# A change to a kernel

A Trainium2 kernel in raw Bass. Each change is traced through the code before it is run; then its result is given, and at the end why.

## The inputs

From the reference program:

~~~python
kernel_name = 'mk_decoder_postln_d1_seqx_r4_18b121'
~~~

The reference program's inputs, by name, type and shape:

~~~text
x: float32 [8, 112, 256]
ctx_1024: float32 [8, 375, 256]
mask_Bx1x1xS2_ff0: float32 [8, 1, 1, 375]
L0_attn_W1: float32 [256, 256]
L0_attn_b1: float32 [256]
L0_attn_W2: float32 [256, 256]
L0_attn_b2: float32 [256]
L0_attn_W3: float32 [256, 256]
L0_attn_b3: float32 [256]
L0_attn_W4: float32 [256, 256]
L0_attn_b4: float32 [256]
L0_xattn_cq_w: float32 [256, 256]
L0_xattn_cq_b: float32 [256]
L0_xattn_ck_w: float32 [256, 256]
L0_xattn_ck_b: float32 [256]
L0_xattn_cv_w: float32 [256, 256]
L0_xattn_cv_b: float32 [256]
L0_xattn_co_w: float32 [256, 256]
L0_xattn_co_b: float32 [256]
L0_xattn_co_g: float32 [256]
L0_xattn_co_be: float32 [256]
L0_xattn_sq_w: float32 [256, 256]
L0_xattn_sq_b: float32 [256]
L0_xattn_sk_w: float32 [256, 256]
L0_xattn_sk_b: float32 [256]
L0_xattn_sv_w: float32 [256, 256]
L0_xattn_sv_b: float32 [256]
L0_xattn_so_w: float32 [256, 256]
L0_xattn_so_b: float32 [256]
L0_xattn_so_g: float32 [256]
L0_xattn_so_be: float32 [256]
L0_xattn_fi_w: float32 [256, 1024]
L0_xattn_fi_b: float32 [1024]
L0_xattn_fo_w: float32 [1024, 256]
L0_xattn_fo_b: float32 [256]
L0_xattn_fo_g: float32 [256]
L0_xattn_fo_be: float32 [256]
L0_ffn_centroids: float32 [8, 256]
L0_ffn_gamma: float32 [8, 256]
L0_ffn_beta: float32 [8, 256]
L0_ffn_W1: float32 [8, 1024, 256]
L0_ffn_b1: float32 [8, 1024]
L0_ffn_W2: float32 [8, 256, 1024]
L0_ffn_b2: float32 [8, 256]
~~~

## The kernel

This version passes the check below. Parts that the changes do not touch are left out, as marked.

~~~python
import numpy as np
import concourse.bass as bass
from concourse import mybir
from contextlib import ExitStack, nullcontext
F32 = mybir.dt.float32
I32 = mybir.dt.int32
U32 = mybir.dt.uint32
ALU = mybir.AluOpType
ACT = mybir.ActivationFunctionType
AX = mybir.AxisListType
B, S, D, KX = 8, 112, 256, 375
H, HD = 16, 16
F, E = 1024, 8
C = D // 128
FC = F // 128
FEED = [((0, 1), 34), ((2, 3), 39), ((4, 5), 45), ((6,), 48), ((7,), 52)]
FN = max(len(batches) for batches, _ in FEED) * S
KP, KC = 125, 3
HG = 4
NG = H // HG
GROUPS = B * NG
HB = 128 // HD
VW = D + HD
EXTRA = (B * S - 1) // 128
TILES = E + EXTRA
XW = D + 4
ALPHA, TOKEN, MEAN, RSTD = range(D, XW)
NR = 6
RS, RP, RO = 4, 2, 2
EPS = 1e-5
FAR = 4096.0
COLS = dict(b1=0, b2=2, b3=4, cqb=6, ckb=8, cvb=10, sqb=12, skb=14, svb=16, fib=18, cog=26, cobe=28,
            sog=30, sobe=32, gamma=34, beta=50, moeb1=66, cent=130)
NCOLS = 146
ROWS = ["b4", "cob", "cog", "cobe", "sob", "sog", "sobe", "fob", "fog", "fobe"]
WEIGHTS = ["W1", "W2", "W3", "W4", "cq", "ck", "cv", "co", "sq", "sk", "sv", "so"]
def steps():
    ticks = {}
    def at(t, stage, i, rank):
        ticks.setdefault(t, []).append((rank, stage, i))
    for u in range(B):
        a = u if u < 4 else 4 * u - 9
        for rank, (stage, lag) in enumerate((("aqk", -9), ("av", -9), ("as", -8), ("at", -7), ("apv", -6), ("ay", -5),
                                             ("ab", -4), ("ax", -3))):
            at(a + lag, stage, u, 10 + rank)
        c = NG * u
        at(-4 if u == 0 else c - 2, "ckv", u, 30)
        for rank, (stage, i, lag) in enumerate((("cq", u, -2), ("cqb", C * u, -1), ("cqb", C * u + 1, 0),
                                                ("cob", u, 6), ("cot", u, 7), ("cy", u, 8), ("cb", u, 9), ("cx", u, 10),
                                                ("sqk", u, 11), ("sv", u, 11), ("sqb", C * u, 12), ("sqb", C * u + 1, 13),
                                                ("sob", u, 19), ("sot", u, 20), ("sy", u, 21), ("sb", u, 22), ("sx", u, 23))):
            at(c + lag, stage, i, 31 + rank)
        for g in range(NG):
            n = c + g
            for rank, (stage, lag) in enumerate((("cs", 0), ("ct", 1), ("ss", 13), ("cpv", 2), ("st", 14), ("spv", 15))):
                at(n + lag, stage, n, rank)
    for q, (batches, start) in enumerate(FEED):
        for f in range(FC):
            at(start, "f1", q * FC + f, 60 + f)
        for j, u in enumerate(batches):
            for rank, (stage, lag) in enumerate((("f2", 1), ("zf", 2), ("zb", 3), ("zn", 4), ("zx", 4), ("sc", 5), ("rk", 6))):
                at(start + lag + j, stage, u, 70 + rank)
    return [(stage, i) for t in sorted(ticks) for _, stage, i in sorted(ticks[t])]
STEPS = steps()
PLACE = {stage: n for n, stage in enumerate(STEPS)}
def number(increments):
    count, before = 0, {}
    for stage in STEPS:
        if stage[0] in increments:
            before[stage] = count
            count += increments[stage[0]]
    return before, count
OUT, N_OUT = number(dict(aqk=2 * C, av=1, apv=1, ay=1, ax=1, ckv=C + KC, cq=C, cpv=1, cob=1, cot=1, cy=1, cx=1,
                         sqk=2 * C, sv=1, spv=1, sob=1, sot=1, sy=1, sx=1, f2=1, zx=1, sc=1, rk=1))
SCORE, N_SCORE = number({"as": 1, "cs": HG, "ss": 1, "f1": 1})
PT, N_PT = number({"at": 1, "ct": KC, "st": 1})
OPENED, N_NORM = number(dict(ay=1, cy=1, sy=1, f2=1, zf=1))
FINISHED, _ = number(dict(ab=1, cb=1, sb=1, zf=1, zb=1))
FINISHES = dict(ay="ab", cy="cb", sy="sb", f2="zf", zf="zb")
PROBS, _ = number({"as": 1, "cs": HG, "ss": HG})
MASKED, _ = number({"cs": HG})
NEGMAX, _ = number({"as": 1, "ss": 1})
NORMED, _ = number({"at": 1})
SPREAD, _ = number({"cqb": 1, "sqb": 1})
RESID, _ = number(dict(ab=1, cb=1, sb=1))
HIDDEN, _ = number({"f1": 1})
KEPT, _ = number({"cq": 1})
def decoder_layer(nc, xT, xrow, ctxT, mask, weights, fi, fo, cols, rows, b2rows, moe, x_slots, x_more, out):
    ctx = ExitStack()
    with ctx:
        def sb(name, shape, dt=F32):
            return ctx.enter_context(nc.sbuf_tensor(name, shape, dt))
        def sem(name):
            return ctx.enter_context(nc.semaphore(name))
        MOE_WORDS = E * 2 * C * F
        ARENA = 48834
        arena = sb("arena", [128, ARENA])
        top = [0]
        def take(words):
            top[0] += words
            assert top[0] <= ARENA, top
            return arena[:, top[0] - words:top[0]]
        def ring(words, shape, n=2):
            names, sizes = shape
            return take(n * words).rearrange(f"p (r {' '.join(names)}) -> p r {' '.join(names)}", r=n, **dict(zip(names, sizes)))
        rows_T = (("c", "s"), (C, S))
        wA = take(4 * C * D).rearrange("p (w c n) -> p w c n", w=4, c=C)
        xT_sb = take(B * C * S).rearrange("p (b c s) -> p b c s", b=B, c=C)
        QTa, KTa, OTa = ring(C * S, rows_T), ring(C * S, rows_T), ring(C * S, rows_T)
        va = take(4 * D).rearrange("p (u v) -> p u v", u=4)
        probsA = take(2 * S).rearrange("p (r s) -> p r s", r=2)
        probsTA = take(2 * S).rearrange("p (r s) -> p r s", r=2)
        first_end = top[0]
        wC = take(4 * C * D).rearrange("p (w c n) -> p w c n", w=4, c=C)
        x1T = ring(C * S, rows_T, 4)
        QTc, OTc = ring(C * S, rows_T, 1), ring(C * S, rows_T, 1)
        keysT = take(2 * C * KX).rearrange("p (r c k) -> p r c k", r=2, c=C)
        context = take(2 * C * KX).rearrange("p (r c k) -> p r c k", r=2, c=C)
        values = take(2 * KC * VW).rearrange("p (r k v) -> p r k v", r=2, k=KC)
        masks = take(2 * KX).rearrange("p (r k) -> p r k", r=2)
        qheadsC = take(C * HB * S).rearrange("p (c h s) -> p c h s", c=C, h=HB)
        probsC = take(2 * HG * KX).rearrange("p (r k) -> p r k", r=2 * HG)
        probsTC = take(2 * KC * HG * S).rearrange("p (r k n) -> p r k n", r=2, k=KC)
        headsTC = take(2 * NG * S).rearrange("p (r g s) -> p r g s", r=2, g=NG)
        headsC = take(D)
        cross_end = top[0]
        wS = take(4 * C * D).rearrange("p (w c n) -> p w c n", w=4, c=C)
        x2T = ring(C * S, rows_T)
        QTs, KTs, OTs = ring(C * S, rows_T, 1), ring(C * S, rows_T), ring(C * S, rows_T, 1)
        vrows = take(2 * VW).rearrange("p (u v) -> p u v", u=2)
        qheadsS = take(C * HB * S).rearrange("p (c h s) -> p c h s", c=C, h=HB)
        probsS = take(2 * HG * S).rearrange("p (r k) -> p r k", r=2 * HG)
        probsTS = take(2 * HG * S).rearrange("p (r k n) -> p r k n", r=2, k=1)
        headsTS = take(2 * NG * S).rearrange("p (r g s) -> p r g s", r=2, g=NG)
        headsS = take(D)
        take(max(0, MOE_WORDS - top[0]))
        self_end = top[0]
        fi_sb = take(C * F).rearrange("p (c f) -> p c f", c=C)
        resid = take(B * D).rearrange("p (u d) -> p u d", u=B)
        ybuf = take(NR * D).rearrange("p (r d) -> p r d", r=NR)
        x3T = take(C * B * S).rearrange("p (c n) -> p c n", c=C)
        x5T = ring(C * S, rows_T)
        hiddenT = take(2 * FC * FN).rearrange("p (r f n) -> p r f n", r=2, f=FC)
        zero = arena[:, top[0] - XW:top[0]]
        fo_sb = take(FC * D).rearrange("p (f d) -> p f d", f=FC)
        spread = take(len(ROWS) * D).rearrange("p (r d) -> p r d", r=len(ROWS))
        R = {name: spread[0:S, i] for i, name in enumerate(ROWS)}
        W = {name: (wA, wC, wS)[i // 4][:, i % 4] for i, name in enumerate(WEIGHTS)}
        moe_w = arena[:, 0:MOE_WORDS].rearrange("p (e w) -> p e w", e=E)
        words = MOE_WORDS // E
        assert first_end >= words and cross_end >= 5 * words and self_end >= MOE_WORDS and E * D <= C * F, (first_end, cross_end, self_end)
        late = [MOE_WORDS]
        def take_late(words):
            late[0] += words
            assert late[0] <= ARENA
            return arena[:, late[0] - words:late[0]]
        b2_sb = take_late(E * D).rearrange("p (e d) -> p e d", e=E)
        xs = take_late(4 * XW).rearrange("p (r d) -> p r d", r=4)
        xsn = take_late(2 * D).rearrange("p (r d) -> p r d", r=2)
        xsT = take_late(2 * C * 128).rearrange("p (r c s) -> p r c s", r=2, c=C)
        hid = take_late(F).rearrange("p (h f) -> p h f", h=2)
        hidT = take_late(2 * F).rearrange("p (r f s) -> p r f s", r=2, f=FC)
        yrow = take_late(2 * D).rearrange("p (r d) -> p r d", r=2)
        ys = take_late(2 * D).rearrange("p (r d) -> p r d", r=2)
        xrows = sb("xrows", [128, B, XW])
        x1 = xrows[:, :, 0:D]
        consts = sb("consts", [128, NCOLS])
        ident = sb("ident", [128, 128])
        qmask = sb("qmask", [128, HB])
        negmax = {k: sb("negmax" + k, [128, B, h]) for k, h in (("a", 1), ("c", H), ("s", H))}
        sums = {k: sb("sums" + k, [128, B, h]) for k, h in (("a", 1), ("c", H), ("s", H))}
        recips = {k: sb("recips" + k, [128, B, h]) for k, h in (("a", 1), ("c", H), ("s", H))}
        stats = sb("stats", [128, NR, 6])
        stats5 = sb("stats5", [128, 6])
        meanvar = sb("meanvar", [128, NR, 2])
        vareps = sb("vareps", [128, NR, 1])
        rstd = sb("rstd", [128, NR, 1])
        scal = sb("scal", [128, 3])
        lower = sb("lower", [S, S])
        ones = sb("ones", [S, 128])
        rev = sb("rev", [128, E])
        token = sb("token", [128, B])
        first = sb("first", [128, B])
        best = sb("best", [128, B])
        ex = sb("ex", [128, B])
        marked = sb("marked", [128, E])
        onehot = sb("onehot", [128, B, E])
        chosen = sb("chosen", [128, B, E])
        ranked_for = sb("ranked_for", [128, E])
        rank = sb("rank", [128, B])
        ebase = sb("ebase", [128, B])
        spare = sb("spare", [128, 2, B])
        past = sb("past", [128, B])
        slotf = sb("slotf", [128, B])
        token_slot = sb("token_slot", [128, B], U32)
        token_slot2 = sb("token_slot2", [128, B], U32)
        thr = sb("thr", [128, E, EXTRA])
        over = sb("over", [128, E, EXTRA])
        nmore = sb("nmore", [128, E])
        ends = sb("ends", [128, E])
        base = sb("base", [128, E])
        rt = sb("rt", [128, B, E])
        tidx = sb("tidx", [128, EXTRA, E - 1])
        tge = sb("tge", [128, EXTRA, E - 1])
        tilef = sb("tilef", [128, EXTRA])
        tile_expert = sb("tile_expert", [128, EXTRA + 1], I32)
        tile_token = sb("tile_token", [128, TILES], U32)
        bank = [ctx.enter_context(nc.psum_tensor(f"bank{i}", [128, 512], F32)) for i in range(8)]
        score_bank, pt_bank, out_bank = bank[0:RS], bank[RS:RS + RP], bank[RS + RP:]
        def col(name, i=0, p=128):
            return consts[0:p, COLS[name] + i:COLS[name] + i + 1]
        w_first, w_second, w_cross, w_self, w_ffn = sem("w_first"), sem("w_second"), sem("w_cross"), sem("w_self"), sem("w_ffn")
        consts_in, rows_in, x_early_in, x_late_in, xrow_in, zero_in, moe_b2_in = [sem(n) for n in (
            "consts_in", "rows_in", "x_early_in", "x_late_in", "xrow_in", "zero_in", "moe_b2_in")]
        ctx_in, mask_in = (sem("ctx_in0"), sem("ctx_in1")), (sem("mask_in0"), sem("mask_in1"))
        setup, setup_dve, pool_setup, biases_added = sem("setup"), sem("setup_dve"), sem("pool_setup"), sem("biases_added")
        (out_full, out_free, score_full, pt_full, pt_free, scores_masked, negmax_ready, probs_ready, probs_normed,
         qheads_ready, stats_ready, vareps_ready, rstd_ready, norm_done, resid_ready, x1_biased, hidden_ready,
         dve_chain, pool_chain) = [sem(n) for n in (
            "out_full out_free score_full pt_full pt_free scores_masked negmax_ready probs_ready probs_normed "
            "qheads_ready stats_ready vareps_ready rstd_ready norm_done resid_ready x1_biased hidden_ready "
            "dve_chain pool_chain").split()]
        (e_chain, x5_stats, x5_vareps, x5_rstd, best_ready, exped, alphaed, picked, placed, scattered, totals, more_placed,
         more_scattered, moe_in0, t_normed, t_xT_full, t_xT_ready, t_rows_full, t_rows_copied, t_hid_full, t_hid_ready,
         t_y_full, t_y_added, t_stats, t_rstd, t_y_ready, y_sent) = [sem(n) for n in (
            "e_chain x5_stats x5_vareps x5_rstd best_ready exped alphaed picked placed scattered totals more_placed "
            "more_scattered moe_in0 t_normed t_xT_full t_xT_ready t_rows_full t_rows_copied t_hid_full t_hid_ready "
            "t_y_full t_y_added t_stats t_rstd t_y_ready y_sent").split()]
# ... lines 229 to 236 left out
        def group(n):
            u, g = divmod(n, NG)
            return u, g, g * HG // HB, (g * HG) % HB
        def further_tiles(engine, experts=True):
            engine.wait_ge(more_placed, 3)
            loaded = [engine.value_load(tile_expert[0:1, c:c + 1], min_val=0, max_val=E - 1)
                      for c in (*range(EXTRA if experts else 0), EXTRA)]
            return loaded[-1], loaded[:-1]
        def when_used(engine, used, j):
            return engine.If(used > j - E) if j >= E else nullcontext()
# ... lines 247 to 286 left out
        def _(pe):
            mm = nc.tensor.matmul
            def out_slot(n):
                if n >= RO:
                    pe.wait_ge(out_free, n - RO + 1)
                return out_bank[n % RO]
            def score_slot(n):
                if n >= RS:
                    pe.wait_ge(*score_release[n - RS])
                return score_bank[n % RS]
            def pt_slot(n):
                if n >= RP:
                    pe.wait_ge(pt_free, n - RP + 1)
                return pt_bank[n % RP]
            def project_T(slot, w, m, src, n=S):
                dst = out_slot(slot)
                for k in range(C):
                    last = mm(dst[:, 0:n], w[:, k, m * 128:(m + 1) * 128], src[:, k], start=k == 0, stop=k == C - 1)
                last.then_inc(out_full, 1)
            def project_rows(slot, src, w, rows=S):
                dst = out_slot(slot)
                for k in range(C):
                    last = mm(dst[0:rows, 0:D], src[:, k], w[:, k], start=k == 0, stop=k == C - 1)
                last.then_inc(out_full, 1)
            def transposed_rows(slot, src):
                dst = out_slot(slot)
                for m in range(C):
                    last = nc.tensor.transpose(dst[:, m * S:(m + 1) * S], src[:, m * 128:(m + 1) * 128], ident[0:S, 0:S])
                last.then_inc(out_full, 1)
# ... lines 316 to 483 left out
                        if j < E:
                            for f in range(FC):
                                for c in range(C):
                                    last = mm(bank[2 * (j % 2) + f // 4][:, f % 4 * 128:(f % 4 + 1) * 128],
                                              w1[:, c, f * 128:(f + 1) * 128], xsT[:, j % 2, c], start=c == 0, stop=c == C - 1)
                                if f % 4 == 3:
                                    last.then_inc(t_hid_full, 1)
                        else:
                            for half in range(2):
                                for c in range(C):
                                    last = mm(bank[2 * (j % 2) + half][:, :], xsT[:, j % 2, c], w1[:, c, half * 512:(half + 1) * 512],
                                              start=c == 0, stop=c == C - 1)
                                last.then_inc(t_rows_full, 1)
                j = t - 1
                if 0 <= j < TILES:
                    with when_used(pe, used, j):
                        pe.wait_ge(t_hid_ready, 2 * (j + 1))
                        if j == 1:
                            pe.wait_ge(more_placed, 1)
                        if j >= 2:
                            pe.wait_ge(t_y_added, j - 1)
                        w2 = moe_w[:, bass.ds(expert[j], 1), C * F:].rearrange("p e (f d) -> p (e f) d", f=FC)
                        for f in range(FC):
                            last = mm(bank[6 + j % 2][:, 0:D], hidT[:, j % 2, f], w2[:, f], start=f == 0, stop=f == FC - 1)
                        last.then_inc(t_y_full, 1)
                j = t
                if E <= j < TILES:
                    with when_used(pe, used, j):
                        for half in range(2):
                            pe.wait_ge(t_rows_copied, 2 * (j - E) + half + 1)
                            for f in range(4):
                                last = nc.tensor.transpose(bank[2 * (j % 2) + half][:, f * 128:(f + 1) * 128],
                                                           hid[:, half, f * 128:(f + 1) * 128], ident[:, :])
                            last.then_inc(t_hid_full, 1)
        @block.vector
        def _(dve):
            v = nc.vector
            chain = [0]
            def link(ins):
                chain[0] += 1
                ins.then_inc(dve_chain, 1)
            def linked():
                dve.wait_ge(dve_chain, chain[0])
            dve.wait_ge(setup, 1)
            v.reduce_sum(qmask[:, :], ident[:, :].rearrange("p (h d) -> p h d", d=HD), axis=AX.X).then_inc(setup_dve, 1)
            dve.wait_ge(setup_dve, 1)
            v.tensor_scalar(qmask[:, :], qmask[:, :], 1.0 / HD ** 0.5, None, ALU.mult).then_inc(setup_dve, 1)
            dve.wait_ge(setup, 6)
            dve.wait_ge(consts_in, 16)
            def full(n):
                dve.wait_ge(out_full, n + 1)
                return out_bank[n % RO]
            def open_norm(stage, i):
                k = OPENED[stage, i]
                if k >= NR:
                    was, wi = next(s for s, n in OPENED.items() if n == k - NR)
                    dve.wait_ge(norm_done, FINISHED[FINISHES[was], wi] + 1)
                    if was in ("cy", "sy"):
                        dve.wait_ge(out_full, OUT[was[0] + "x", wi] + 1)
                        dve.wait_ge(resid_ready, B + RESID[was[0] + "b", wi] + 1)
                return k
            def take_stats(k):
                v.bn_stats(stats[0:S, k % NR], ybuf[0:S, k % NR]).then_inc(dve_chain, 1)
                chain[0] += 1
                linked()
                v.bn_aggr(meanvar[0:S, k % NR], stats[0:S, k % NR]).then_inc(stats_ready, 1)
            for stage, i in STEPS:
                kind, slot = stage[0], OUT.get((stage, i))
                if stage in ("aqk", "sqk"):
                    q, kk, bq, bk = (QTa, KTa, "b1", "b2") if kind == "a" else (QTs, KTs, "sqb", "skb")
                    for n, (dst, bias) in enumerate(((q, bq), (kk, bk))):
                        for m in range(C):
                            src = full(slot + n * C + m)
                            if kind == "a" and n == 0:
                                v.tensor_scalar(dst[:, i % 2, m], src[:, 0:S], col(bias, m), 1.0 / D ** 0.5, ALU.add, ALU.mult)\
                                    .then_inc(out_free, 1)
                            else:
                                v.tensor_scalar(dst[:, i % 2 if dst is not QTs else 0, m], src[:, 0:S], col(bias, m), None, ALU.add).then_inc(out_free, 1)
                elif stage in ("av", "sv"):
                    src = full(slot)
                    dst = va[0:S, i % 4] if kind == "a" else vrows[0:S, i % 2, 0:D]
                    v.tensor_copy(dst, src[0:S, 0:D]).then_inc(out_free, 1)
                elif stage == "as":
                    s = SCORE[stage, i]
                    dve.wait_ge(score_full, s + 1)
                    v.tensor_reduce(negmax["a"][0:S, i], score_bank[s % RS][0:S, 0:S], AX.X, ALU.max, negate=True)\
                        .then_inc(negmax_ready, 1)
                elif stage == "at":
                    dve.wait_ge(probs_ready, PROBS["as", i] + 1)
                    link(v.reciprocal(recips["a"][0:S, i], sums["a"][0:S, i]))
                    linked()
                    v.tensor_scalar(probsA[0:S, i % 2], probsA[0:S, i % 2], recips["a"][0:S, i], None, ALU.mult)\
                        .then_inc(probs_normed, 1)
                elif stage in ("apv", "cot", "sot"):
                    src = full(slot)
                    dst, bias = {"a": (OTa, "b3"), "c": (OTc, "cvb"), "s": (OTs, "svb")}[kind]
                    r = i % 2 if kind == "a" else 0
                    v.tensor_scalar(dst[:, r, 0], src[:, 0:S], col(bias, 0), None, ALU.add)
                    v.tensor_scalar(dst[:, r, 1], src[:, S:2 * S], col(bias, 1), None, ALU.add).then_inc(out_free, 1)
                elif stage in ("ay", "cy", "sy", "f2"):
                    k = open_norm(stage, i)
                    src = full(slot)
                    made = {"ay": lambda: i, "cy": lambda: B + RESID["ab", i], "sy": lambda: B + RESID["cb", i],
                            "f2": lambda: B + RESID["sb", i]}[stage]()
                    dve.wait_ge(resid_ready, made + 1)
                    v.tensor_tensor(ybuf[0:S, k % NR], src[0:S, 0:D], resid[0:S, i], ALU.add).then_inc(out_free, 1)
                    dve.wait_ge(out_free, slot + 1)
                    take_stats(k)
                elif stage in ("ab", "cb", "sb", "zb"):
                    k = OPENED[{"a": "ay", "c": "cy", "s": "sy", "z": "zf"}[kind], i]
                    dve.wait_ge(rstd_ready, k + 1)
                    dst = x1[0:S, i] if kind in "az" else ybuf[0:S, k % NR]
                    v.tensor_scalar(dst, ybuf[0:S, k % NR], meanvar[0:S, k % NR, 0:1], rstd[0:S, k % NR], ALU.subtract, ALU.mult)\
                        .then_inc(norm_done, 1)
                elif stage in ("ax", "zx"):
                    src = full(slot)
                    dst = x1T[:, i % 4] if kind == "a" else x5T[:, i % 2]
                    v.tensor_copy(dst, src[:, 0:2 * S].rearrange("p (c s) -> p c s", c=C)).then_inc(out_free, 1)
                elif stage in ("cx", "sx"):
                    src = full(slot)
                    gain, shift = ("cog", "cobe") if kind == "c" else ("sog", "sobe")
                    for c in range(C):
                        dst = x2T[:, i % 2, c] if kind == "c" else x3T[:, c, i * S:(i + 1) * S]
                        last = v.tensor_scalar(dst, src[:, c * S:(c + 1) * S], col(gain, c), col(shift, c), ALU.mult, ALU.add)
                    last.then_inc(out_free, 1)
                elif stage == "ckv":
                    for m in range(C):
                        src = full(slot + m)
                        v.tensor_scalar(keysT[:, i % 2, m], src[:, 0:KX], col("ckb", m), None, ALU.add).then_inc(out_free, 1)
                    for c in range(KC):
                        src = full(slot + C + c)
                        v.tensor_copy(values[0:KP, i % 2, c, 0:D], src[0:KP, 0:D]).then_inc(out_free, 1)
                elif stage == "cq":
                    for m in range(C):
                        src = full(slot + m)
                        v.tensor_scalar(QTc[:, 0, m], src[:, 0:S], col("cqb", m), None, ALU.add).then_inc(out_free, 1)
                elif stage in ("cqb", "sqb"):
                    u, m = divmod(i, C)
                    dve.wait_ge(out_free, OUT["cq", u] + C if kind == "c" else OUT["sqk", u] + C)
                    if u >= 1:
                        n = NG * (u - 1) + NG // C * (m + 1) - 1
                        dve.wait_ge(score_full, SCORE[kind + "s", n] + (HG if kind == "c" else 1))
                    q, dst = (QTc, qheadsC) if kind == "c" else (QTs, qheadsS)
                    v.tensor_tensor(dst[:, m], q[:, 0, m:m + 1].to_broadcast([128, HB, S]),
                                    qmask[:, :].unsqueeze(2).to_broadcast([128, HB, S]), ALU.mult).then_inc(qheads_ready, 1)
                elif stage == "cs":
                    u, g, m, h = group(i)
                    if g == 0:
                        dve.wait_ge(mask_in[u % 2], 16 * (u // 2 + 1))
                    if i >= 2:
                        dve.wait_ge(pt_full, PT["ct", i - 2] + KC)
                    for j in range(HG):
                        s = SCORE[stage, i] + j
                        dve.wait_ge(score_full, s + 1)
                        v.tensor_tensor_reduce(out=probsC[0:S, (i % 2) * HG + j], in0=score_bank[s % RS][0:S, 0:KX], in1=masks[0:S, u % 2],
                                               scale=-1.0, scalar=3.0e38, op0=ALU.add, op1=ALU.min,
                                               accum_out=negmax["c"][0:S, u, g * HG + j:g * HG + j + 1]).then_inc(scores_masked, 1)
                elif stage == "ss":
                    u, g, m, h = group(i)
                    s = SCORE[stage, i]
                    dve.wait_ge(score_full, s + 1)
                    v.tensor_reduce(negmax["s"][0:S, u, g * HG:(g + 1) * HG],
                                    score_bank[s % RS][0:S, 0:HG * S].rearrange("p (j s) -> p j s", j=HG), AX.X, ALU.max,
                                    negate=True).then_inc(negmax_ready, 1)
                elif stage in ("cpv", "spv"):
                    u, g = divmod(i, NG)
                    src = full(slot)
                    v.tensor_copy((headsTC if kind == "c" else headsTS)[:, u % 2, g], src[:, 0:S]).then_inc(out_free, 1)
                elif stage in ("cob", "sob"):
                    src = full(slot)
                    dve.wait_ge(probs_ready, PROBS[kind + "s", NG * i + NG - 1] + HG)
                    link(v.reciprocal(recips[kind][0:S, i], sums[kind][0:S, i]))
                    linked()
                    v.tensor_tensor((headsC if kind == "c" else headsS)[0:S].rearrange("p (h d) -> p h d", d=HD),
                                    src[0:S, :].rearrange("p (h d) -> p h d", d=2 * HD)[:, :, 0:HD],
                                    recips[kind][0:S, i].unsqueeze(2).to_broadcast([S, H, HD]), ALU.mult).then_inc(out_free, 1)
                elif stage == "zf":
                    kf = OPENED["f2", i]
                    dve.wait_ge(rstd_ready, kf + 1)
                    k = open_norm(stage, i)
                    link(v.scalar_tensor_tensor(ybuf[0:S, kf % NR], ybuf[0:S, kf % NR], meanvar[0:S, kf % NR, 0:1], R["fog"],
                                                ALU.subtract, ALU.mult))
                    linked()
                    dve.wait_ge(x1_biased, KEPT["cq", i] + 1)
                    v.scalar_tensor_tensor(ybuf[0:S, k % NR], ybuf[0:S, kf % NR], rstd[0:S, kf % NR], x1[0:S, i],
                                           ALU.mult, ALU.add).then_inc(norm_done, 1)
                    dve.wait_ge(norm_done, FINISHED[stage, i] + 1)
                    take_stats(k)
                elif stage == "zn":
                    dve.wait_ge(norm_done, FINISHED["zb", i] + 1)
                    link(v.bn_stats(stats5[0:S], x1[0:S, i]))
                    linked()
                    v.bn_aggr(xrows[0:S, i, MEAN:MEAN + 2], stats5[0:S]).then_inc(x5_stats, 1)
                elif stage == "sc":
                    src = full(slot)
                    if i == 0:
                        dve.wait_ge(setup, 18)
                    v.tensor_reduce(best[0:S, i:i + 1], src[0:S, 0:E], AX.X, ALU.max).then_inc(best_ready, 1)
                    dve.wait_ge(best_ready, i + 1)
                    v.scalar_tensor_tensor(marked[0:S], src[0:S, 0:E], best[0:S, i:i + 1], rev[0:S], ALU.is_equal, ALU.mult)\
                        .then_inc(out_free, 1)
                    dve.wait_ge(out_free, slot + 1)
                    link(v.tensor_reduce(first[0:S, i:i + 1], marked[0:S], AX.X, ALU.max))
                    linked()
                    link(v.tensor_scalar(onehot[0:S, i], marked[0:S], first[0:S, i:i + 1], None, ALU.is_equal))
                    linked()
                    if i:
                        v.tensor_tensor(chosen[0:S, i], chosen[0:S, i - 1], onehot[0:S, i], ALU.add).then_inc(picked, 1)
                    else:
                        v.tensor_copy(chosen[0:S, i], onehot[0:S, i]).then_inc(picked, 1)
                    link(v.tensor_scalar(ebase[0:S, i:i + 1], first[0:S, i:i + 1], -128.0, 128.0 * E, ALU.mult, ALU.add))
                    dve.wait_ge(exped, i + 1)
                    link(v.tensor_scalar(ex[0:S, i:i + 1], ex[0:S, i:i + 1], 1.0, 2.0, ALU.add, ALU.mult))
                    linked()
                    v.reciprocal(xrows[0:S, i, ALPHA:ALPHA + 1], ex[0:S, i:i + 1]).then_inc(alphaed, 1)
                elif stage == "rk":
                    src = full(slot)
                    v.tensor_tensor_reduce(out=ranked_for[0:S], in0=src[0:S, 0:E], in1=onehot[0:S, i], scale=1.0, scalar=0.0,
                                           op0=ALU.mult, op1=ALU.add, accum_out=rank[0:S, i:i + 1]).then_inc(out_free, 1)
                    dve.wait_ge(out_free, slot + 1)
                    link(v.tensor_scalar(past[0:S, i:i + 1], rank[0:S, i:i + 1], 127.5, FAR, ALU.is_gt, ALU.mult))
                    linked()
                    link(v.scalar_tensor_tensor(slotf[0:S, i:i + 1], rank[0:S, i:i + 1], ebase[0:S, i:i + 1], past[0:S, i:i + 1],
                                                ALU.add, ALU.max))
                    linked()
                    v.tensor_scalar(token_slot[0:S, i:i + 1], slotf[0:S, i:i + 1], spare[0:S, 0, i:i + 1], None, ALU.min).then_inc(placed, 1)
            dve.wait_ge(out_free, N_OUT)
            def place_rest():
                ec = [0]
                def elink(ins):
                    ec[0] += 1
                    ins.then_inc(e_chain, 1)
                    dve.wait_ge(e_chain, ec[0])
                dve.wait_ge(totals, 1)
                v.tensor_tensor(over[:, :, :], bank[7][:, 0:E].unsqueeze(2).to_broadcast([128, E, EXTRA]), thr[:, :, :], ALU.is_gt)\
                    .then_inc(more_placed, 1)
                dve.wait_ge(more_placed, 1)
                elink(v.reduce_sum(nmore[:, :], over[:, :, :], axis=AX.X))
                elink(v.tensor_copy(ends[:, 0:1], nmore[:, 0:1]))
                for e in range(1, E):
                    elink(v.tensor_tensor(ends[:, e:e + 1], ends[:, e - 1:e], nmore[:, e:e + 1], ALU.add))
                elink(v.tensor_tensor(base[:, :], ends[:, :], nmore[:, :], ALU.subtract))
                elink(v.tensor_scalar(base[:, :], base[:, :], 128.0, -128.0, ALU.mult, ALU.add))
                elink(v.tensor_tensor(rt[0:S], onehot[0:S], base[0:S].unsqueeze(1).to_broadcast([S, B, E]), ALU.mult))
                elink(v.reduce_sum(slotf[0:S], rt[0:S], axis=AX.X))
                elink(v.tensor_tensor(slotf[0:S], slotf[0:S], rank[0:S], ALU.add))
                elink(v.tensor_scalar(past[0:S], rank[0:S], 127.5, FAR, ALU.is_lt, ALU.mult))
                elink(v.tensor_tensor(slotf[0:S], slotf[0:S], past[0:S], ALU.max))
                v.tensor_tensor(token_slot2[0:S], slotf[0:S], spare[0:S, 1], ALU.min).then_inc(more_placed, 1)
                elink(v.tensor_tensor(tge[:, :, :], tidx[:, :, :], ends[:, 0:E - 1].unsqueeze(1).to_broadcast([128, EXTRA, E - 1]),
                                      ALU.is_ge))
                elink(v.reduce_sum(tilef[:, :], tge[:, :, :], axis=AX.X))
                v.tensor_copy(tile_expert[:, EXTRA:], ends[:, E - 1:])
                v.tensor_copy(tile_expert[:, 0:EXTRA], tilef[:, :]).then_inc(more_placed, 1)
            expert = list(range(E))
            def normalise_tile(j):
                dve.wait_ge(tile_in[j % 4], 16 * (j // 4 + 1))
                x = xs[:, j % 4]
                if j >= 2:
                    dve.wait_ge(t_xT_full, j - 1)
                v.tensor_scalar(xsn[:, j % 2], x[:, 0:D], x[:, MEAN:MEAN + 1], x[:, RSTD:RSTD + 1], ALU.subtract, ALU.mult)\
                    .then_inc(t_normed, 1)
                v.tensor_copy(tile_token[:, j:j + 1], x[:, TOKEN:TOKEN + 1])
            def gain_tile(j):
                dve.wait_ge(t_xT_full, j + 1)
                if j >= 2:
                    dve.wait_ge(*((t_hid_full, 2 * (j - 1)) if j - 2 < E else (t_rows_full, 2 * (j - 1 - E))))
                for c in range(C):
                    g = consts[:, bass.ds(expert[j] * C + COLS["gamma"] + c, 1)]
                    b = consts[:, bass.ds(expert[j] * C + COLS["beta"] + c, 1)]
                    last = v.tensor_scalar(xsT[:, j % 2, c], bank[4 + j % 2][:, c * 128:(c + 1) * 128], g, b, ALU.mult, ALU.add)
                last.then_inc(t_xT_ready, 1)
            def add_tile(j):
                if j == 0:
                    dve.wait_ge(moe_b2_in, 16)
                if j >= 2:
                    dve.wait_ge(t_y_ready, j - 1)
                dve.wait_ge(t_y_full, j + 1)
                v.tensor_tensor(yrow[:, j % 2], bank[6 + j % 2][:, 0:D],
                                b2_sb[:, bass.ds(expert[j], 1)].rearrange("p e d -> p (e d)"), ALU.add).then_inc(t_y_added, 1)
                dve.wait_ge(t_y_added, j + 1)
                link(v.scalar_tensor_tensor(yrow[:, j % 2], yrow[:, j % 2], xs[:, j % 4, ALPHA:ALPHA + 1], xs[:, j % 4, 0:D],
                                            ALU.mult, ALU.add))
                linked()
                link(v.bn_stats(stats[:, j % NR], yrow[:, j % 2]))
                linked()
                v.bn_aggr(meanvar[:, j % NR], stats[:, j % NR]).then_inc(t_stats, 1)
            def finish_tile(j):
                dve.wait_ge(t_rstd, j + 1)
                if j >= 2:
                    dve.wait_ge(y_sent, 16 * (j - 1))
                v.tensor_scalar(ys[:, j % 2], yrow[:, j % 2], meanvar[:, j % NR, 0:1], rstd[:, j % NR], ALU.subtract, ALU.mult)\
                    .then_inc(t_y_ready, 1)
            normalise_tile(0)
            normalise_tile(1)
            used = None
            for t in range(-1, TILES + 2):
                for j, step in ((t + 1, gain_tile), (t + 2 if t >= 0 else -1, normalise_tile), (t - 1, add_tile), (t - 2, finish_tile)):
                    if 0 <= j < TILES:
                        with when_used(dve, used, j):
                            step(j)
                if t == 0:
                    place_rest()
                    used, more = further_tiles(dve)
                    expert += more
        @block.scalar
        def _(act):
            a = nc.scalar
            act.wait_ge(w_first, 16)
            act.dma_start(wC, weights[:, 4:8]).then_inc(w_cross, 16)
            act.dma_start(spread[0:S].rearrange("p r d -> p (r d)"), rows.to_broadcast([S, len(ROWS) * D])).then_inc(rows_in, 16)
            act.dma_start(wS, weights[:, 8:12]).then_inc(w_self, 16)
            act.dma_start(fi_sb, fi).then_inc(w_ffn, 16)
            act.dma_start(fo_sb, fo).then_inc(w_ffn, 16)
            act.wait_ge(consts_in, 16)
            for stage, i in STEPS:
                kind = stage[0]
                if stage == "as":
                    if i >= 2:
                        act.wait_ge(pt_full, PT["at", i - 2] + 1)
                    act.wait_ge(negmax_ready, NEGMAX[stage, i] + 1)
                    a.activation(probsA[0:S, i % 2], score_bank[SCORE[stage, i] % RS][0:S, 0:S], ACT.Exp,
                                 bias=negmax["a"][0:S, i], accum_out=sums["a"][0:S, i]).then_inc(probs_ready, 1)
                elif stage == "at":
                    if i >= 2:
                        act.wait_ge(out_full, OUT["apv", i - 2] + 1)
                    act.wait_ge(pt_full, PT[stage, i] + 1)
                    a.activation(probsTA[0:S, i % 2], pt_bank[PT[stage, i] % RP][0:S, 0:S], ACT.Copy).then_inc(pt_free, 1)
                elif stage in ("cs", "ss"):
                    u, g, m, h = group(i)
                    if stage == "ss":
                        if i >= 2:
                            act.wait_ge(pt_full, PT["st", i - 2] + 1)
                        act.wait_ge(negmax_ready, NEGMAX[stage, i] + 1)
                    for j in range(HG):
                        at = g * HG + j
                        if stage == "cs":
                            act.wait_ge(scores_masked, MASKED[stage, i] + j + 1)
                            src = dst = probsC[0:S, (i % 2) * HG + j]
                        else:
                            src, dst = score_bank[SCORE[stage, i] % RS][0:S, j * S:(j + 1) * S], probsS[0:S, (i % 2) * HG + j]
                        a.activation(dst, src, ACT.Exp, bias=negmax[kind][0:S, u, at:at + 1], scale=-1.0 if kind == "c" else 1.0,
                                     accum_out=sums[kind][0:S, u, at:at + 1]).then_inc(probs_ready, 1)
                elif stage in ("ct", "st"):
                    kc, kp, probsT = (KC, KP, probsTC) if kind == "c" else (1, S, probsTS)
                    if i >= 2:
                        act.wait_ge(out_full, OUT[kind + "pv", i - 2] + 1)
                    for c in range(kc):
                        act.wait_ge(pt_full, PT[stage, i] + c + 1)
                        a.activation(probsT[0:kp, i % 2, c], pt_bank[(PT[stage, i] + c) % RP][0:kp, 0:HG * S], ACT.Copy)\
                            .then_inc(pt_free, 1)
                elif stage == "f1":
                    q, f = divmod(i, FC)
                    if f == 0 and q == 0:
                        act.wait_ge(zero_in, 16 * TILES)
                    elif f == 0 and q >= 2:
                        act.wait_ge(out_full, OUT["f2", FEED[q - 2][0][-1]] + 1)
                    n = len(FEED[q][0]) * S
                    act.wait_ge(score_full, SCORE[stage, i] + 1)
                    a.activation(hiddenT[:, q % 2, f, 0:n], score_bank[SCORE[stage, i] % RS][:, 0:n], ACT.Gelu, bias=col("fib", f))\
                        .then_inc(hidden_ready, 1)
                elif stage == "sc":
                    act.wait_ge(best_ready, i + 1)
                    a.activation(ex[0:S, i:i + 1], best[0:S, i:i + 1], ACT.Exp, scale=-1.0).then_inc(exped, 1)
            expert, used = list(range(E)), None
            for j in range(TILES):
                if j == E:
                    used, more = further_tiles(act)
                    expert += more
                with when_used(act, used, j):
                    if j >= E:
                        for half in range(2):
                            act.wait_ge(t_rows_full, 2 * (j - E) + half + 1)
                            if j > E:
                                act.wait_ge(t_hid_full, 2 * (j - 1) + half + 1)
                            a.activation(hid[:, half], bank[2 * (j % 2) + half][:, :], ACT.Copy).then_inc(t_rows_copied, 1)
                    if j >= 2:
                        act.wait_ge(t_y_full, j - 1)
                    for half in range(2):
                        act.wait_ge(t_hid_full, 2 * j + half + 1)
                        for f in range(4):
# ... lines 865 to 869 left out
        def _(pool):
# ... lines 871 to 911 left out
            def inverse_deviation(k, rows, stats_sem, ready_sem, n, eps=0):
                pool.wait_ge(stats_sem, n + 1)
                g.tensor_tensor(vareps[0:rows, k % NR], meanvar[0:rows, k % NR, 1:2], scal[0:rows, eps:eps + 1], ALU.add).then_inc(vareps_ready, 1)
                vareps_count[0] += 1
                pool.wait_ge(vareps_ready, vareps_count[0])
                g.tensor_tensor(rstd[0:rows, k % NR], vareps[0:rows, k % NR], scal[0:rows, 1:2], ALU.pow).then_inc(ready_sem, 1)
# ... lines 918 to 921 left out
            for stage, i in STEPS:
# ... lines 923 to 931 left out
                elif stage == "zn":
                    pool.wait_ge(x5_stats, i + 1)
                    g.tensor_tensor(xrows[0:S, i, RSTD:RSTD + 1], xrows[0:S, i, RSTD:RSTD + 1], scal[0:S, 0:1], ALU.add)\
                        .then_inc(x5_vareps, 1)
# ... lines 936 to 974 left out
def kernel(**inputs):
# ... lines 976 to 979 left out
    def chunks(w):
        return w.reshape(-1, 128, w.shape[-1]).transpose(1, 0, 2)
    def columns(v):
        return v.reshape(-1, 128).T
# ... lines 984 to 1008 left out
    ap = {n: nc.dram_tensor(n, v.shape, mybir.dt.from_np(v.dtype), kind="ExternalInput").ap() for n, v in arrays.items()}
    x_slots = nc.dram_tensor("x_slots", ((E + B) * 128, XW), F32, kind="Internal").ap()
    x_more = nc.dram_tensor("x_more", ((EXTRA + B) * 128, XW), F32, kind="Internal").ap()
    out = nc.dram_tensor("out", (B * S + 128, D), F32, kind="ExternalOutput").ap()
# ... lines 1013 to 1016 left out
~~~

## The check

Each version is built for the chip and then run in the instruction-level simulator with its race detector on. The run must end, and the outputs must be finite and agree with the reference within bounds. A version can fail by a data race, a semaphore race, a deadlock, NaN or inf, wrong values, a read of memory that it has not written, or a refusal by the build. The simulator fills memory that was never written with NaN and refuses most reads of bytes that still belong to an earlier tile. The race detector takes semaphore waits and drains, with what follows from them, as order. Queue order serves between TensorE's matmuls and transposes, except in the row-tile case below; on another engine it does not order a compute instruction's write after an earlier compute instruction's read, whatever the distance. It also counts as data races, when nothing orders them, two engines on one PSUM bank and 32-partition quadrant, reads included; two matmuls from different row tiles of one tiling mode into one bank and quadrant; and two Pool instructions in which different Q7 cores both read or both write the same 16 partitions, the cores being counted from each operand's start partition. A wait on an engine's compute instruction covers its earlier compute instructions. Most reads of SBUF or PSUM bytes last written under another tensor's name are refused, padding included.

## Change 1, to the kernel above

~~~diff
--- before.py
+++ after.py
@@ -26,7 +26,7 @@
 XW = D + 4
 ALPHA, TOKEN, MEAN, RSTD = range(D, XW)
 NR = 6
-RS, RP, RO = 4, 2, 2
+RS, RP, RO = 2, 2, 4
 EPS = 1e-5
 FAR = 4096.0
 COLS = dict(b1=0, b2=2, b3=4, cqb=6, ckb=8, cvb=10, sqb=12, skb=14, svb=16, fib=18, cog=26, cobe=28,
@@ -671,6 +671,8 @@
                     take_stats(k)
                 elif stage == "zn":
                     dve.wait_ge(norm_done, FINISHED["zb", i] + 1)
+                    if i:
+                        dve.wait_ge(x5_stats, i)
                     link(v.bn_stats(stats5[0:S], x1[0:S, i]))
                     linked()
                     v.bn_aggr(xrows[0:S, i, MEAN:MEAN + 2], stats5[0:S]).then_inc(x5_stats, 1)
~~~

### Trace

1. Hunk 1 changes `RS, RP, RO` from 4, 2, 2 to 2, 2, 4. The score ring becomes banks 0-1, the pt ring banks 2-3, and the out ring banks 4-7. Hunk 2 adds `dve.wait_ge(x5_stats, i)` in "zn" for i >= 1, in front of the `stats5` write.

2. Ring arithmetic. 2+2+4 = 8 banks. Every index is `n % RO`, `s % RS` or `% RP`, on PE as well as DVE and ACT, so producer and consumer stay together. `out_slot(n)` now waits for `out_free` n-3, which means slot n-4 has been drained. `score_slot(n)` waits on `score_release[n-2]`. The lines that build that table are left out.

3. Can two score banks deadlock "cs", which needs HG = 4 slots? Slots s and s+1 fill, and s+2 needs the release of s. DVE masks j=0 after `score_full` s+1 and increments `scores_masked`; it needs nothing from j=2. Its `pt_full` wait, for ct(i-2), concerns an earlier PE step. The PE loop for "cs" is left out; one score slot and one increment per head are implied by `"cs": HG`.

4. The same question for "ss" and "f1". ACT releases ss after `negmax_ready` and `pt_full` of st(i-2), both earlier. f1 takes 8 slots, more than either ring size; ACT drains each in order, and its q >= 2 wait is on an f2 many ticks earlier (q=2 at tick 45, f2(1) at tick 36). All printed waits point back along `STEPS`, so no cycle appears.

5. Does the looser out ring drop an order that DVE was using? Under RO=2, `full(n)` proved DVE's own work through slot n-2 complete; now it proves only n-4. Each DVE reuse needs testing.

6. `stats5`: zn(2) is at tick 43, zn(3) at tick 44. Between them come zx(2) at slot s, spv(29) at s+1 and sot(6) at s+2. Formerly `full(s+2)` implied zx(2) freed, hence the earlier `bn_aggr` done. With RO=4 it does not. The new wait supplies this: at i=3, `x5_stats` >= 3 counts the aggregates 0, 1, 2. Batches run 0..7 in order and only DVE's zn increments the semaphore, so at i=7 the value is already going to reach 7. No hang and no ambiguous increment.

7. Other DVE reuses. QTc: cqb(u, m=1) at tick c reads it, cq(u+1) at c+2 rewrites it; cs(4u+2) at c+2 consumes the m=1 heads, and its `score_full` follows that DVE result. QTs is alike: ss(4u+2) at c+15 precedes sqk(u+1). QTa: as(u) is seen by DVE one tick before aqk(u+2) in the tightest part. OTa: ay(u) at u-5, apv(u+2) at u-4. These hold without RO.

8. headsC, OTc, headsTC, values and vrows are rewritten only after DVE has waited for the PE output that consumed them: for example cpv(4u+3) at c+5 against ckv(u+2) at c+6, and spv(4u+3) at c+18 against sv(u+2) at c+19. x5T: sc(4) at tick 50 precedes zx(6) at 52. ybuf, stats and meanvar have `open_norm`'s explicit waits and `take_stats`'s links. marked, chosen and ranked_for are followed by `linked()` waits, which cover earlier DVE work.

9. Could a PE operand lean on the old out spacing? Those operand waits are left out. Nothing printed shows such a dependence.

10. Tail banks. Tile transposes use 4-5, now out banks. DVE waits `out_free, N_OUT` before `normalise_tile(0)`, and the xsn data is needed for the transpose, so all out reads are over. Banks 2-3, now pt, are touched later still, and ACT's pt copies precede its f1 work, on which f2 depends.

11. Bank 7 holds the totals. Slots per batch total 40, so N_OUT = 320; slot 319 lands on bank 7 under both 319 % 2 = 1 and 319 % 4 = 3. The final user of bank 7 is the same rk(7) as formerly.

12. One engine pair per bank: each slot keeps its writer-reader handoff, as the Trainium skill's PSUM page demands per bank and quadrant.

13. Weighing: the riskiest access is the `stats5` rewrite at zn(3), closed by `dve.wait_ge(x5_stats, i)`. The residual doubt is in left-out PE waits. The forecast is a pass.

Verdict before the run: it passes the check (chance of passing: 80 in 100).

### Result

The version passed the check.

## Why change 1 passed

A near version failed with a data race:

~~~text
RaceCondition: Single-core race (core 0)
WRITE(stats5) without proper synchronization with prior op READ(stats5) which is DVE instruction #806, but this WRITE is only synchronized with DVE instructions through #805.
Prior Instruction I-5790 : DVE BNStatsAggregate wait:S[dve_chain]>=72 out=[dt.float32@xrows_set+778:[[2080, 112], [1, 2]]] in=[dt.float32@stats5_set:[[6, 112], [1, 6]]]  update:S[x5_stats]++1
Current Instruction I-5801 : DVE BNStats wait:S[norm_done]>=30 out=[dt.float32@stats5_set:[[6, 112], [1, 6]]] in=[dt.float32@xrows_set+780:[[2080, 112], [1, 256]]]  update:S[dve_chain]++1
~~~

From that version to this one:

~~~diff
--- before.py
+++ after.py
@@ -672,4 +672,6 @@
                 elif stage == "zn":
                     dve.wait_ge(norm_done, FINISHED["zb", i] + 1)
+                    if i:
+                        dve.wait_ge(x5_stats, i)
                     link(v.bn_stats(stats5[0:S], x1[0:S, i]))
                     linked()
~~~

The easiest place to break is the single scratch `stats5`. Each `zn` writes it with `v.bn_stats(stats5[0:S], x1[0:S, i])` and reads it with `bn_aggr`, which increments `x5_stats`. Without the new wait, nothing in `zn` itself orders zn(3)'s write after zn(2)'s read.

In the original kernel the out ring did so indirectly. Between zn(2) at tick 43 and zn(3) at tick 44, DVE takes zx(2), spv(29) and sot(6), slots s to s+2. With RO=2, PE fills s+2 only after `out_free` reaches s+1, that is after zx(2)'s copy, which follows the aggregate on DVE. With RO=4, filling s+2 waits only for slot s-2, so that order is gone.

The near version shows it. Its prior op writes `xrows_set+778`, which is 2*260+258, the MEAN column of batch 2. Its current op reads `xrows_set+780`, batch 3, and waits `norm_done>=30`, the count of zb(3). The write is ordered only through #805, and the read is #806. `dve.wait_ge(x5_stats, i)` makes zn(3) wait for 3 aggregates, which include batch 2's.

The deciding rule is the check's: a wait or an explicit drain, not queue order, must order a DVE write after an earlier read. What a chip would do without the wait was not run.

The trace in hindsight. The forecast was right. Step 6 decided it: it found zn(2) and zn(3), counted slots s to s+2, and closed the pair with the new wait; the message names the same pair. Step 4 is false in "both earlier": the `negmax_ready` wait is `NEGMAX[stage, i] + 1`, the same step's own reduction; only the `pt_full` wait is for st(i-2). Step 10 is false in "ACT's pt copies precede its f1 work": f1 starts at tick 34 while st(31) is at tick 45; only the f1 groups at 45, 48 and 52 follow every pt copy, which is still enough. Step 12 is false in "One engine pair per bank": for `as` and `ss` DVE and ACT both read the score bank that PE filled, and ACT's wait on `negmax_ready` puts its read after DVE's. Steps 3 and 9 rested on left-out PE lines; the pass settles those doubts for the check.

To carry over. When a ring of banks is deepened, look for each single scratch buffer whose reuse was ordered only through the ring's free-slot wait, and count the slots between its last read and next write against the old and the new depth.
